# A change to a kernel

A Trainium2 kernel in raw Bass. Each change is traced through the code before it is run; then its result is given, and at the end why.

## The inputs

From the reference program:

~~~python
kernel_name = 'mk_adaln_d1_jaxref_r4_22f9aa'
~~~

The reference program's inputs, by name, type and shape:

~~~text
L0_attn_x: float32 [2, 1024, 512]
L0_attn_Wq: float32 [512, 512]
L0_attn_Wk: float32 [32, 512]
L0_attn_Wv: float32 [32, 512]
L0_attn_Wo: float32 [512, 512]
L0_attn_w_pre: float32 [512]
L0_attn_w_qn: float32 [32]
L0_attn_w_kn: float32 [32]
L0_ffn_router_weight: float32 [64, 512]
L0_ffn_e_bias: float32 [64]
L0_ffn_w_gate: float32 [64, 512, 176]
L0_ffn_w_up: float32 [64, 512, 176]
L0_ffn_w_down: float32 [64, 176, 512]
L0_ffn_sh_gate: float32 [512, 176]
L0_ffn_sh_up: float32 [512, 176]
L0_ffn_sh_down: float32 [176, 512]
L0_c: float32 [2, 512]
L0_wmod: float32 [512, 3072]
~~~

## The kernel

This version passes the check below. Parts that the changes do not touch are left out, as marked.

~~~python
import concourse.bass as bass
from concourse import mybir
from contextlib import ExitStack
B, S, D = 2, 1024, 512
H, HD = 16, 32
P = 128
NTOK = B * S
TPB = S // P
NT = NTOK // P
CH = 512
TPC = CH // P
QC = S // CH
KC = D // P
GH = 4
NG = H // GH
E, EI, TOPK, GROUPS, TOPG = 64, 176, 8, 8, 4
CAP = 2 * 1024 * TOPK // E
HALVES = CAP // P
NSLOT = E * CAP
ROUTED_SCALE = 2.5
LN_EPS, RMS_EPS = 1e-5, 1e-6
EXTRA = CAP
IA = 112
IB = EI - IA
NSH = NTOK // CAP
UNITS_B = sum(NG * 2 * TPC * (qc + 1) for qc in range(QC))
PVS_B = UNITS_B // 2
C_ID = 0
C_COS = P
C_SIN = C_COS + TPB * HD
C_EROW = C_SIN + TPB * HD
C_TRI = C_EROW + E
C_TRASH = C_TRI + GROUPS * GROUPS
NCONST = C_TRASH + TPB * TOPK
def build_program(nc, x, c_t, wmod, wq_t, wkv_t, wo_t, w_pre, w_qn, w_kn, router_t, e_bias,
                  gate_up, w_down, sh_gate_up, sh_down, consts, masks, tokids, slot_init, out):
    f32, f32r, bf16, i32 = mybir.dt.float32, mybir.dt.float32r, mybir.dt.bfloat16, mybir.dt.int32
    ALU, ACT, AX = mybir.AluOpType, mybir.ActivationFunctionType, mybir.AxisListType
    ds = bass.ds
    h2_dram = nc.dram_tensor("h2_dram", [NTOK + EXTRA, D + E], f32).ap()
    acc_dram = nc.dram_tensor("acc_dram", [NTOK + EXTRA, D], f32).ap()
    rows_dram = nc.dram_tensor("rows_dram", [B, 4 * D], f32).ap()
    slot_dram = nc.dram_tensor("slot_dram", [NSLOT + TPB * TOPK * P, 1], i32).ap()
    ctx = ExitStack()
    with ctx:
        def sem(name):
            return ctx.enter_context(nc.semaphore(name))
        def sb(where, name, shape, dt=f32):
            return where.enter_context(nc.sbuf_tensor(name, shape, dt))
# ... lines 50 to 96 left out
        RG = TPB * GROUPS
# ... lines 98 to 181 left out
        ps = ctx.enter_context(nc.psum_tensor("ps", [P, 8, 512], f32))
        def pair(n):
            return ps[:, 2 * n:2 * n + 2, :]
# ... lines 185 to 213 left out
        s_zero = sem("s_zero")
        s_rows, s_rows_out, s_gates = sem("s_rows"), sem("s_rows_out"), sem("s_gates")
        (s_var, s_rstd, s_xn, s_xT, s_hT, s_q, s_qk, s_square, s_rope, s_ms, s_rr, s_parts, s_pack, s_packT, s_mm,
         s_max, s_nmax, s_st, s_qT) = (sem("s_" + n) for n in (
             "var", "rstd", "xn", "xT", "hT", "q", "qk", "square", "rope", "ms", "rr", "parts", "pack", "packT", "mm",
             "max", "nmax", "st", "qT"))
        s_sc, s_exp, s_mask, s_pv, s_on, s_sq = (sem("s_" + n) for n in ("sc", "exp", "mask", "pv", "on", "sq"))
        (s_oss, s_oms, s_orstd, s_at, s_atd, s_var2, s_rstd2, s_h2, s_h2t, s_h2T, s_lg, s_ex, s_sel, s_pos,
         s_pay) = (sem("s_" + n) for n in (
             "oss", "oms", "orstd", "at", "atd", "var2", "rstd2", "h2", "h2t", "h2T", "lg", "ex", "sel", "pos",
             "pay"))
        s_T, s_xa, s_xd, s_gu, s_act, s_hidden, s_hh, s_hid, s_dn, s_ya, s_yd = (sem("s_e" + n) for n in (
            "T", "xa", "xd", "gu", "act", "hidden", "hh", "hid", "dn", "ya", "yd"))
        s_guh, s_gul, s_dh, s_dl, s_dp, s_shh, s_shl = (sem("s_" + n) for n in (
            "guh", "gul", "dh", "dl", "dp", "shh", "shl"))
        s_from, s_to, s_fin = sem("s_from"), sem("s_to"), sem("s_fin")
        s_ot = sem("s_ot")
        s_yfree = sem("s_yfree")
        s_step = sem("s_step")
        def hold(eng, semaphore, value):
            eng.wait_ge(semaphore, value)
            eng.sem_inc(s_step, 1)
        def xtile(t):
            return xres[:, ds(t, 1), :].rearrange("p a n -> p (a n)")
        def rows(b, tile):
            return tile[:, ds(b, 1), :].rearrange("p a n -> p (a n)")
        BESIDE = (TPC, TPC + 1)
        KEYS = NG * TPC
        MAXES = [sum(2 * H if j in BESIDE else H for j in range(i)) for i in range(TPB + 1)]
        def unit_of(b, qc, g, kt, pr):
            return b * UNITS_B + qc * (NG * 2 * TPC) + g * (2 * TPC * (qc + 1)) + (2 * kt + pr)
        def stack_bank(i, q4):
            return 7 - q4 % 2 if i in BESIDE else 5 + 2 * (q4 % 2)
        def beside(i, slot):
            return (i - TPC) * (H // 2) + slot // 2
        AT_PROJECT, AT_TURN, AT_LOGITS = 1, 5, 7
        OUT_BANKS = (4, 6, 2, 3)
        STORED = (TPC + TPC // 2, TPC // 2)
        SLOTTED = 16 * TPB * TOPK
        block = ctx.enter_context(nc.Block())
        @block.sync
        def _(sp):
            sp.dma_start(ct_s[:, :, :], c_t).then_inc(s_mod_in, 16)
            wv = wmod.rearrange("(c p) n -> p c n", p=P)
            xv = x.rearrange("(t p) n -> p t n", p=P)
            sp.dma_start(wmod_s[:, :, 0:2 * D], wv[:, :, 0:2 * D]).then_inc(s_mod_in, 16)
            for c in range(4):
                sp.dma_start(xres[:, 4 * c:4 * c + 4, :], xv[:, 4 * c:4 * c + 4, :]).then_inc(s_x, 16)
            for k in range(2):
                cols = slice((2 + 2 * k) * D, (4 + 2 * k) * D)
                sp.dma_start(wmod_s[:, :, cols], wv[:, :, cols]).then_inc(s_rows_in[k], 16)
            sp.dma_start(slot_dram[0:NSLOT, :].rearrange("(p s) c -> p (s c)", p=P), slot_init).then_inc(s_slot_init, 16)
            sp.wait_ge(s_rows, 1)
            sp.dma_start(rows_dram, mod_rows[:, :, :].rearrange("b n d -> b (n d)")).then_inc(s_rows_out, 16)
            sp.wait_ge(s_rows_out, 16)
            for b in range(B):
                sp.dma_start(mods[:, :, b, :], rows_dram[b, :].rearrange("(n d) -> n d", d=D).unsqueeze(0)
                             .to_broadcast([P, 4, D])).then_inc(s_gates, 16)
            sp.wait_ge(s_zero, 1)
            zeros = h2[:, :, :].rearrange("p a n -> p (a n)")
            sp.dma_start(h2_dram[NTOK:NTOK + EXTRA, :].rearrange("(t p) n -> p t n", p=P),
                         zeros[:, 0:D + E].unsqueeze(1).to_broadcast([P, EXTRA // P, D + E])).then_inc(s_init, 16)
            sp.dma_start(acc_dram.rearrange("(t p) n -> p t n", p=P),
                         zeros[:, 0:D].unsqueeze(1).to_broadcast([P, (NTOK + EXTRA) // P, D])).then_inc(s_init, 16)
            with sp.Fori(0, B) as b:
                with sp.Fori(0, TPC) as ii:
                    t = b * TPB + ii
# ... lines 281 to 293 left out
            def load_up(e, p):
                sp.dma_start(e_gu[p][:, :, :], gate_up[ds(e, 1), :, :, :].rearrange("a p c n -> p (a c) n"))\
                  .then_inc(s_wu[p], 16)
            def load_down(e, p):
                sp.dma_start(e_d[p][:, 0, :], w_down[ds(e, 1), 0:IA, :].rearrange("a i n -> (a i) n"))\
                  .then_inc(s_wd[p], 16)
                sp.dma_start(e_d[p][0:IB, 1, :], w_down[ds(e, 1), IA:EI, :].rearrange("a i n -> (a i) n"))\
                  .then_inc(s_wd[p], 16)
# ... lines 302 to 327 left out
        def _(pool):
            def inv_sqrt(dst, src, n):
                return pool.tensor_tensor(dst, src, mhalf[:, 0:n], ALU.pow)
            def fill_slots(ii):
                for j in range(TOPK):
                    pool.indirect_dma_start(
                        out=slot_dram, out_offset=bass.IndirectOffsetOnAxis(ap=idx8[:, ii, j:j + 1], axis=0),
                        in_=pay[:, ii:ii + 1], in_offset=None).then_inc(s_slot, 16)
# ... lines 336 to 341 left out
            def head_rms(b, i):
                hold(pool, s_ms, b * TPB + (i + 1))
                inv_sqrt(rr[:, :], ms[:, :], H + 1).then_inc(s_rr, 1)
            def tile_rstd(t, slot):
                hold(pool, s_var2, t + 1)
                inv_sqrt(rstd2[:, slot:slot + 1], ve2[:, slot:slot + 1], 1).then_inc(s_rstd2, 1)
            def causal(b, qc, g, kt):
                hold(pool, s_exp, unit_of(b, qc, g, kt, 0) + 4)
                dd = kt - TPC * qc
                tile = probs[:, kt % 2, :, dd * P:dd * P + P]
                pool.affine_select(out=tile, in_=tile, compare_op=ALU.is_ge, fill=0.0, base=0,
                                   pattern=[[0, GH], [1, P]], channel_multiplier=-1).then_inc(s_mask, 1)
            def row_rms(b, qc):
                hold(pool, s_oms, b * QC + (qc + 1))
                inv_sqrt(orstd[:, qc, :], oms[:, :], TPC).then_inc(s_orstd, 1)
            with pool.Fori(0, B) as b:
                head_rms(b, 0)
                hold(pool, s_pay, b + 1)
                for i in range(TPB):
                    if i + 1 < TPB:
                        head_rms(b, i + 1)
                    if i in BESIDE:
                        for k in range(beside(i, 0), beside(i, H)):
                            causal(b, 0, k // TPC, k % TPC)
                    if i == BESIDE[1]:
                        row_rms(b, 0)
                    fill_slots(i)
# ... lines 369 to 387 left out
            def gather(e, q):
                hold(pool, s_xd, e + (NSH - 1))
                pool.tensor_copy(from_ix[q][:, :], slots[:, ds(e * HALVES, HALVES)]).then_inc(s_from, 1)
                hold(pool, s_from, e + 1)
                for h in range(HALVES):
                    pool.indirect_dma_start(
                        out=xg[q % 2][:, h, :], out_offset=None, in_=h2_dram,
                        in_offset=bass.IndirectOffsetOnAxis(ap=from_ix[q][:, h:h + 1], axis=0)).then_inc(s_eg[q % 2], 16)
            def down_lo(e, p):
                hold(pool, s_dh, e + 1)
                pool.tensor_tensor(e_d_lo[p][:, :], e_d[p][:, 0, :], e_d_hi[p][0:IA, 0, :].bitcast(f32), ALU.subtract)\
                    .then_inc(s_dp, 1)
            def add_rows(e, q):
                pool.tensor_copy(to_ix[q][:, :], slots[:, ds(e * HALVES, HALVES)]).then_inc(s_to, 1)
                hold(pool, s_to, e + 1)
                hold(pool, s_ya, e + NSH + 1)
                hold(pool, s_yd, e + NSH + 1)
                pool.wait_ge(s_added, e * (16 * HALVES))
                pool.sem_inc(s_yfree, 1)
                for h in range(HALVES):
                    pool.indirect_dma_start(
                        out=acc_dram, out_offset=bass.IndirectOffsetOnAxis(ap=to_ix[q][:, h:h + 1], axis=0),
                        in_=y[q % 2][:, h, :], in_offset=None, compute_op=ALU.add).then_inc(s_added, 16)
# ... lines 411 to 427 left out
        def _(act):
# ... lines 429 to 441 left out
            def modulate(b, i):
                t = b * TPB + i
                hold(act, s_xT, t + 1)
                hold(act, s_q, b * TPB + max(i - 1, 0))
                for cc in range(KC):
                    last = act.activation(hT[:, i % 2, cc, :], ps[:, 6, cc * P:(cc + 1) * P], ACT.Identity,
                                          bias=mcol[:, 0, cc, ds(b, 1)], scale=mcol[:, 1, cc, ds(b, 1)])
                last.then_inc(s_hT, 1)
            def project(b, i):
                t = b * TPB + i
                hold(act, s_rope, t)
                hold(act, s_on, b * (QC * NG))
                act.wait_ge(s_q, t + 1)
                act.activation(qk[:, 0:H, :], ps[:, 6 if i - 2 in BESIDE else 4, :].rearrange("p (h d) -> p h d", d=HD), ACT.Copy)
                act.activation(qk[:, H, :], ps[:, 7, 0:HD], ACT.Copy)
                act.activation(v_sb[:, i, :], ps[:, 7, HD:2 * HD], ACT.Copy).then_inc(s_qk, 1)
                act.wait_ge(s_qk, t + 1)
                act.activation(sq[:, :, :], qk[:, :, :], ACT.Square).then_inc(s_square, 1)
            def pack(b, i):
                t = b * TPB + i
                act.wait_ge(s_pack, t + 1)
                act.activation(qpT[:, :, :], ps[:, 6 if i in BESIDE else 5, :].rearrange("p (g t) -> p g t", t=P), ACT.Copy)
                act.activation(kT[:, i * P:i * P + P], ps[:, 7, 0:P], ACT.Copy)
                for j in range(GH):
                    r = slice(HD * j, HD * j + HD)
                    last = act.activation(kpad[r, j, i * P:i * P + P], ps[r, 7, P:2 * P], ACT.Copy)
                last.then_inc(s_packT, 1)
            def stack(b, i):
                ii = i % TPC
                for q4 in range(NG):
                    act.wait_ge(s_st, (b * TPB + i) * NG + q4 + 1)
                    act.activation(qT[:, GH * q4:GH * q4 + GH, ii * P:ii * P + P],
                                   ps[:, stack_bank(i, q4), :].rearrange("p (g t) -> p g t", t=P), ACT.Copy)\
                       .then_inc(s_qT, 1)
            act.wait_ge(s_modv, 1)
            act.wait_ge(s_rows_out, 16)
            act.sem_inc(s_exp, 2)
            def exponentials_of(b, qc, g, kt, buffers):
                off = max(0, kt - TPC * qc) * P
                pv = b * PVS_B + qc * (NG * TPC) + g * (TPC * (qc + 1)) + kt
                hold(act, s_pv, pv + 1)
                for pr in range(2):
                    hold(act, s_sc, unit_of(b, qc, g, kt, pr) + 1)
                    act.activation(probs[:, kt % 2, 2 * pr:2 * pr + 2, off:CH],
                                   pair(buffers[pr])[:, :, off:CH], ACT.Exp).then_inc(s_exp, 1)
            def exponentials(b, qc):
                with act.Fori(0, NG) as g:
                    for kt in range(TPC * (qc + 1)):
                        exponentials_of(b, qc, g, kt, (0, 1))
                        if kt == AT_TURN + 1:
                            rows_T(b * TPB + g, 6, 0, b * TPB + g)
            def rows_T(t, bank, slot, routed):
                hold(act, s_lg, routed)
                act.wait_ge(s_h2t, t + 1)
                act.activation(h2T[:, slot, :, :], ps[:, bank, :].rearrange("p (c t) -> p c t", t=P), ACT.Copy)\
                   .then_inc(s_h2T, 1)
            with act.Fori(0, B) as b:
                hold(act, s_wts_out, b * 16)
                modulate(b, 0)
                modulate(b, 1)
                project(b, 0)
                modulate(b, 2)
                project(b, 1)
                for i in range(TPB):
                    pack(b, i)
                    if i in BESIDE:
                        for k in range(beside(i, 0), beside(i, H)):
                            exponentials_of(b, 0, k // TPC, k % TPC, (0, 0))
                    if i + 2 < TPB:
                        project(b, i + 2)
                    if i + 3 < TPB:
                        modulate(b, i + 3)
                    if i == BESIDE[1]:
                        stack(b, i - 1)
                    if i != BESIDE[0]:
                        stack(b, i)
                exponentials(b, 1)
                for ii in range(TPC):
                    rows_T(b * TPB + (TPC + ii), ii % 2, ii % 2, b * TPB + (TPC + max(ii - 1, 0)))
                hold(act, s_lg, (b + 1) * TPB)
                act.activation(ex[:, :, :], ps[:, 7, :].rearrange("p (t e) -> p t e", e=E), ACT.Exp,
                               scale=-1.0).then_inc(s_ex, 1)
            flat = "p a n -> p (a n)"
            def rows_hi(n, p):
                hold(act, s_gu, n + 1)
                act.wait_ge(s_T, n + 3)
                act.activation(x_hi[p][:, :, :].rearrange(flat), pair(0).rearrange(flat), ACT.Copy).then_inc(s_xa, 1)
            def gates(n, p):
                hold(act, s_hidden, n + 1)
                act.wait_ge(s_gu, n + 3)
                act.activation(gact_a[p][:, :], ps[0:IA, 2 + p, 0:CAP], ACT.Silu)
                act.activation(gact_b[p][:, :], ps[0:IB, 4 + p, 0:CAP], ACT.Silu).then_inc(s_act, 1)
            def hidden_hi(n, p):
                hold(act, s_dn, n + 1)
                act.wait_ge(s_hidden, n + 3)
                act.activation(hid_hi[p][0:IA, 0, :], hid[:, 0, :], ACT.Copy)
                for r in range(2):
                    last = act.activation(hid_hi[p][r * IB:(r + 1) * IB, 1, :], hid[0:IB, 1, :], ACT.Copy)
                last.then_inc(s_hh, 1)
            def split_down(hi, whole):
                act.activation(hi[0:IA, 0, :], whole[:, 0, :], ACT.Copy)
                return act.activation(hi[0:IB, 1, :], whole[0:IB, 1, :], ACT.Copy)
            def up_hi(e, p, loads):
                hold(act, s_gu, e + (NSH + 1))
                hold(act, s_wu[p], loads * 16)
                act.activation(e_gu_hi[p][:, :, :].rearrange(flat), e_gu[p][:, :, :].rearrange(flat), ACT.Copy)\
                   .then_inc(s_guh, 1)
            def down_hi(e, p, loads):
                hold(act, s_dn, e + (NSH + 1))
                hold(act, s_wd[p], loads * 32)
                split_down(e_d_hi[p], e_d[p]).then_inc(s_dh, 1)
# ... lines 553 to 558 left out
            hidden_hi(0, 0)
            def step(n, p):
                gates(n + 1, 1 - p)
                rows_hi(n + 2, p)
                hidden_hi(n + 1, 1 - p)
            with act.Fori(0, NSH // 2 - 1) as i:
                for p in range(2):
                    step(i * 2 + p, p)
            up_hi(0, 0, 1)
            step(NSH - 2, 0)
            up_hi(1, 1, 1)
            down_hi(0, 0, 1)
            step(NSH - 1, 1)
            def weighted(e, p):
                hold(act, s_yfree, e)
                hold(act, s_dn, e + NSH + 3)
                act.activation(y[p][:, 0, :], ps[:, 6, :], ACT.Copy,
                               scale=weight[:, ds(e * HALVES, 1)]).then_inc(s_ya, 1)
            with act.Fori(0, E // 2 - 1) as i:
                for p in range(2):
                    e = i * 2 + p
                    up_hi(e + 2, p, i + 2)
                    down_hi(e + 1, 1 - p, i + (1 + p))
                    step(e + NSH, p)
                    weighted(e, p)
            down_hi(E - 1, 1, E // 2)
# ... lines 585 to 588 left out
            ov = out.rearrange("(t p) n -> p t n", p=P)
            for c in range(NT // TPC):
                act.wait_ge(s_fin, c + 1)
                act.dma_start(ov[:, TPC * c:TPC * c + TPC, :], xres[:, TPC * c:TPC * c + TPC, :]).then_inc(s_out, 16)
        @block.tensor
        def _(pe):
            pe.wait_ge(s_silu, 1)
            for m in range(2):
                for cc in range(KC):
                    for k in range(KC):
                        col = (m * KC + cc) * B
                        last = pe.matmul(ps[:, 0, col:col + B], wmod_s[:, k, m * D + cc * P:m * D + (cc + 1) * P],
                                         silu_c[:, k, :], start=(k == 0), stop=(k == KC - 1))
            last.then_inc(s_mod, 1)
            for n, m in enumerate((2, 3, 4, 5)):
                pe.wait_ge(s_rows_in[n // 2], 16)
                for k in range(KC):
                    last = pe.matmul(ps[0:B, 1 + n, :], silu_c[:, k, :], wmod_s[:, k, m * D:(m + 1) * D],
                                     start=(k == 0), stop=(k == KC - 1))
                last.then_inc(s_mod, 1)
            pe.wait_ge(s_small, 112)
            pe.wait_ge(s_weights, 64)
            pe.wait_ge(s_ready, 2)
            pe.sem_inc(s_pv, 2)
            def turn_x(b, i):
                t = b * TPB + i
                pe.wait_ge(s_hT, t)
                pe.wait_ge(s_xn, t + 1)
                for cc in range(KC):
                    last = pe.transpose(ps[:, 6, cc * P:(cc + 1) * P], xn[:, i % 2, cc * P:(cc + 1) * P], ident)
                last.then_inc(s_xT, 1)
            def project(b, i, step):
                t = b * TPB + i
                cc = step % KC
                if step == 0:
                    pe.wait_ge(s_hT, t + 1)
                if step < KC:
                    pe.matmul(ps[:, 6 if i - 2 in BESIDE else 4, :], hT[:, i % 2, cc, :], wq[:, cc, :], start=(cc == 0), stop=(cc == KC - 1))
                else:
                    last = pe.matmul(ps[:, 7, 0:2 * HD], hT[:, i % 2, cc, :], wkv[:, cc, :],
                                     start=(cc == 0), stop=(cc == KC - 1))
                    if step == 2 * KC - 1:
                        last.then_inc(s_q, 1)
            def pack(b, i):
                t = b * TPB + i
                pe.wait_ge(s_parts, t + 1)
                pe.wait_ge(s_qk, t + min(2, TPB - i))
                pe.wait_ge(s_qT, (t - 1 if i == BESIDE[1] else t) * NG)
                if i == BESIDE[1]:
                    pe.wait_ge(s_hT, t + 3)
                pe.transpose(ps[:, 7, 0:P], ks[:, :], ident)
                pe.transpose(ps[:, 7, P:2 * P], kh4[:, :, :].rearrange("p j d -> p (j d)"), ident)
                for g in range(NG):
                    last = pe.transpose(ps[:, 6 if i in BESIDE else 5, g * P:(g + 1) * P],
                                        qh[:, GH * g:GH * g + GH, :].rearrange("p j d -> p (j d)"), ident)
                last.then_inc(s_pack, 1)
            def row_max(b, i):
                t = b * TPB + i
                pe.wait_ge(s_packT, t + 1)
                width = (i + 1) * P
                step = 2 if width <= 512 else 1
                reduced = b * MAXES[TPB] + MAXES[i]
                for h in range(H):
                    if i < TPB - 2 and h % 2:
                        project(b, i + 2, h // 2)
                    query, heads_k = qpT[:, h // GH, :], kpad[:, h % GH, :]
                    if i in BESIDE:
                        pe.wait_ge(s_max, reduced + max(2 * h - 1, 0))
                        pe.matmul(ps[:, 2, :], query, heads_k[:, 0:512], start=True, stop=True).then_inc(s_mm, 1)
                        pe.wait_ge(s_max, reduced + 2 * h)
                        pe.matmul(ps[:, 3, 0:width - 512], query, heads_k[:, 512:width], start=True, stop=False)
                        last = ps[:, 3, width - P - 512:width - 512]
                    else:
                        buf = h // step
                        if h % step == 0:
                            pe.wait_ge(s_max, reduced + max(buf - 1, 0) * step)
                        flat = pair(buf % 2).rearrange("p a n -> p (a n)")
                        at = (h % step) * 512
                        for lo in range(0, width, 512):
                            hi = min(lo + 512, width)
                            pe.matmul(flat[:, at + lo:at + hi], query, heads_k[:, lo:hi], start=True, stop=(hi < width))
                        last = flat[:, at + width - P:at + width]
                    pe.matmul(last, ident_b[:, :], bias_b[:, :], start=False, stop=True).then_inc(s_mm, 1)
                    if i in BESIDE:
                        k = beside(i, h)
                        scores(b, 0, k // TPC, k % TPC, h % 2, 0, 2)
                        behind = k - 2 + h % 2
                        if behind >= 0:
                            (values if h % 2 else sums)(b, 0, behind // TPC, behind % TPC)
            def stack(b, i):
                t = b * TPB + i
                pe.wait_ge(s_nmax, t + 1)
                if i < TPB - 2:
                    pe.wait_ge(s_qk, t + (4 if i == BESIDE[0] else 3))
                if i == BESIDE[0]:
                    pe.wait_ge(s_hT, t + 4)
                if i == BESIDE[1]:
                    pe.wait_ge(s_qT, t * NG)
                for q4 in range(NG):
                    if q4 >= 2:
                        pe.wait_ge(s_qT, t * NG + (q4 - 1))
                    for j in range(GH):
                        last = pe.transpose(ps[:, stack_bank(i, q4), j * P:(j + 1) * P], qs[:, i % 2, GH * q4 + j, :], ident)
                    last.then_inc(s_st, 1)
            def scores(b, qc, g, kt, pr, buffer, free):
                off = max(0, kt - TPC * qc) * P
                hold(pe, s_exp, unit_of(b, qc, g, kt, pr) + free)
                for jj in range(2):
                    last = pe.matmul(ps[:, 2 * buffer + jj, off:CH], kT[:, kt * P:kt * P + P],
                                     qT[:, ds(g * GH + (2 * pr + jj), 1), off:CH], start=True, stop=True)
                last.then_inc(s_sc, 1)
            def accumulate(qc, kt, bank, left):
                off = max(0, kt - TPC * qc) * P
                for j in range(GH):
                    last = pe.matmul(ps[HD * j:HD * j + HD, bank, off:CH], left, probs[:, kt % 2, j, off:CH],
                                     start=(kt == 0), stop=(kt == TPC * (qc + 1) - 1))
                return last
            def values(b, qc, g, kt):
                if kt == 0:
                    pe.wait_ge(s_on, b * (QC * NG) + qc * NG + g)
                if kt >= TPC * qc:
                    pe.wait_ge(s_mask, b * (QC * NG * TPC) + qc * (NG * TPC) + g * TPC + (kt - TPC * qc + 1))
                else:
                    pe.wait_ge(s_exp, unit_of(b, qc, g, kt, 0) + 4)
                accumulate(qc, kt, 4, v_sb[:, kt, :])
            def sums(b, qc, g, kt):
                accumulate(qc, kt, 5, ones[:, :]).then_inc(s_pv, 1)
            def attend(b):
                kts = 2 * TPC
                hold(pe, s_qT, (b + 1) * (TPB * NG))
                with pe.Fori(0, NG) as g:
                    for kt in range(kts):
# ... lines 721 to 734 left out
            def square_sums(b, qc):
                pe.wait_ge(s_sq, b * (QC * NG) + (qc + 1) * NG)
                for ii in range(TPC):
                    last = pe.matmul(ps[:, 5 * qc, ii:ii + 1], osq[:, ii * P:ii * P + P], ones[:, 0:1],
                                     start=True, stop=True)
                last.then_inc(s_oss, 1)
            def out_project(rows_t, bank):
                for g in range(NG):
                    last = pe.matmul(ps[:, bank, :], rows_t[:, g, :], wo[:, g, :], start=(g == 0), stop=(g == NG - 1))
                last.then_inc(s_at, 1)
            def turn(t, bank, slot):
                pe.wait_ge(s_h2, t + 1)
                for cc in range(KC):
                    last = pe.transpose(ps[:, bank, cc * P:(cc + 1) * P], h2[:, slot, cc * P:(cc + 1) * P], ident)
                last.then_inc(s_h2t, 1)
            def logits(t, i, slot):
                pe.wait_ge(s_h2T, t + 1)
                for cc in range(KC):
                    last = pe.matmul(ps[:, 7, ds(i * E, E)], h2T[:, slot, cc, :], rw[:, cc, :],
                                     start=(cc == 0), stop=(cc == KC - 1))
                last.then_inc(s_lg, 1)
            def finish_chunk(b):
                for ii in range(TPC):
                    out_project(oT[:, 1, :, ii * P:ii * P + P], OUT_BANKS[ii])
                for ii in range(TPC):
                    turn(b * TPB + (TPC + ii), ii % 2, ii % 2)
                    if ii:
                        logits(b * TPB + (TPC + ii - 1), TPC + ii - 1, (ii - 1) % 2)
                logits(b * TPB + (TPB - 1), TPB - 1, 1)
            def count(b):
                pe.wait_ge(s_sel, b + 1)
                for i in range(TPB):
                    dst = ps[:, 7, i * E:(i + 1) * E]
                    pe.matmul(dst, ones_b[:, :], seen_b[:, :], start=True, stop=False)
                    for before in range(i):
                        pe.matmul(dst, ones_b[:, :], sel_b[:, before, :], start=False, stop=False)
                    last = pe.matmul(dst, upper_b[:, :], sel_b[:, i, :], start=False, stop=True)
                last.then_inc(s_pos, 1)
            with pe.Fori(0, B) as b:
                turn_x(b, 0)
                turn_x(b, 1)
                pe.wait_ge(s_pay, b + 1)
                for step in range(2 * KC):
                    project(b, 0, step)
                turn_x(b, 2)
                pe.wait_ge(s_qk, b * TPB + 1)
                for step in range(2 * KC):
                    project(b, 1, step)
                for i in range(TPB):
                    pack(b, i)
                    row_max(b, i)
                    if i + 3 < TPB:
                        if i in BESIDE:
                            pe.wait_ge(s_qk, b * TPB + (i + 3))
                        turn_x(b, i + 3)
                    if i == BESIDE[1]:
                        sums(b, 0, NG - 1, TPC - 2)
                        values(b, 0, NG - 1, TPC - 1)
                        sums(b, 0, NG - 1, TPC - 1)
                        stack(b, i - 1)
                    if i != BESIDE[0]:
                        stack(b, i)
                    if i == BESIDE[1]:
                        square_sums(b, 0)
                attend(b)
                square_sums(b, 1)
                finish_chunk(b)
                count(b)
            pe.sem_inc(s_T, 2)
            pe.sem_inc(s_gu, 2)
            pe.sem_inc(s_dn, 2)
            def turn_rows(n, p, arrived, loads):
                pe.wait_ge(s_xa, n)
                pe.wait_ge(s_xd, n)
                pe.wait_ge(arrived[p], loads * 32)
                for cc in range(KC):
                    for h in range(HALVES):
                        col = (cc % 2) * CAP + h * P
                        last = pe.transpose(ps[:, cc // 2, col:col + P], xg[p][:, h, cc * P:(cc + 1) * P], ident)
                last.then_inc(s_T, 1)
            def up(n, p, w_hi, w_lo):
                pe.wait_ge(s_hidden, n + 1)
                pe.wait_ge(s_xa, n + 1)
                both = (ps[:, 4 + p, 0:CAP], IA, 2 * IB)
                gate = (ps[0:IA, 2 + p, 0:CAP], 0, IA)
                upper = (ps[0:IA, 2 + p, CAP:2 * CAP], IA + 2 * IB, IA)
                parts = ((w_hi, x_hi[p]), (w_lo, x_hi[p]), (w_hi, x_lo[p]))
                def products(to, k):
                    dst, col, wide = to
                    w, rows_t = parts[k]
                    for cc in range(KC):
                        last = pe.matmul(dst, w[:, cc, col:col + wide], rows_t[:, cc, :],
                                         start=(k == 0 and cc == 0), stop=(k == 2 and cc == KC - 1))
                    return last
                for to in (both, gate):
# ... lines 830 to 837 left out
            def down(n, p, w_hi, w_lo):
                pe.wait_ge(s_hid, n + 1)
                pe.wait_ge(s_ya, n)
                pe.wait_ge(s_yd, n)
                products = ((hid_hi[p][0:IA, 0, :], w_hi[0:IA, 0, :]), (hid_hi[p][:, 1, :], w_hi[:, 1, :]),
                            (hid_hi[p][0:IA, 0, :], w_lo[:, :]), (hid_lo[p][0:IA, 0, :], w_hi[0:IA, 0, :]),
                            (hid_lo[p][:, 1, :], w_hi[:, 1, :]))
                for h in range(HALVES):
                    for k, (left, w) in enumerate(products):
                        last = pe.matmul(ps[:, 6 + h, :], left[:, h * P:(h + 1) * P], w, start=(k == 0),
                                         stop=(k == len(products) - 1))
                last.then_inc(s_dn, 1)
# ... lines 850 to 859 left out
            def expert_up(e, p):
                pe.wait_ge(s_gul, e + 1)
                up(e + NSH, p, e_gu_hi[p], e_gu_lo[p])
            def expert_down(e, p):
                pe.wait_ge(s_dl, e + 1)
                pe.wait_ge(s_dp, e + 1)
                down(e + NSH, p, e_d_hi[p], e_d_lo[p])
# ... lines 867 to 882 left out
        def _(dve):
# ... lines 884 to 914 left out
            dve.wait_ge(s_weights, 64)
            for cc in range(KC):
                dve.tensor_scalar(wo[:, cc, :], wo[:, cc, :], wpre[:, cc:cc + 1], None, ALU.mult)
            for n in range(4):
                dve.wait_ge(s_mod, n + 2)
# ... lines 920 to 922 left out
                elif n == 2:
                    dve.tensor_scalar(dst, src, 1.0, None, ALU.add)
                else:
                    dve.drain()
                    dve.tensor_scalar(gate_t[:, :], src, 0.0, 0.5, ALU.is_ge, ALU.subtract)
                    dve.drain()
                    dve.scalar_tensor_tensor(gate_a[:, :], gate_t[:, :], 2.0, src, ALU.mult, ALU.mult)
                    dve.drain()
                    dve.tensor_scalar(gate_a[:, :], gate_a[:, :], 0.25, 2.0, ALU.max, ALU.mult)
                    dve.drain()
                    dve.tensor_tensor(dst, gate_t[:, :], gate_a[:, :], ALU.mult)
            dve.drain()
            dve.sem_inc(s_rows, 1)
            dve.sem_inc(s_ready, 1)
            def normalise(b, i):
                dve.wait_ge(s_xT, b * TPB + max(i - 1, 0))
                t = b * TPB + i
                dve.tensor_scalar(xn[:, i % 2, :], xtile(t), mv[:, ds(t, 1), 0], rstd[:, ds(t, 1)],
                                  ALU.subtract, ALU.mult).then_inc(s_xn, 1)
            def rotate(b, i):
                t = b * TPB + i
                half = HD // 2
                shape = [P, H + 1, half]
                dve.drain()
                dve.wait_ge(s_qk, t + 1)
                dve.tensor_tensor(t1[:, :, :], qk[:, :, :], cos[:, i, :].unsqueeze(1).to_broadcast([P, H + 1, HD]), ALU.mult)
                dve.tensor_tensor(t2[:, :, 0:half], qk[:, :, half:HD],
                                  sin[:, i, 0:half].unsqueeze(1).to_broadcast(shape), ALU.mult)
                dve.tensor_tensor(t2[:, :, half:HD], qk[:, :, 0:half],
                                  sin[:, i, half:HD].unsqueeze(1).to_broadcast(shape), ALU.mult)
                dve.wait_ge(s_square, t + 1)
                dve.reduce_sum(ssq[:, :], sq[:, :, :], AX.X).then_inc(s_rope, 1)
                dve.drain()
                dve.tensor_scalar(ms[:, :], ssq[:, :], 1.0 / HD, RMS_EPS, ALU.mult, ALU.add).then_inc(s_ms, 1)
                dve.tensor_tensor(qr[:, :, :], t1[:, :, :], t2[:, :, :], ALU.add)
            def split(b, i):
                t = b * TPB + i
                q_parts = qs[:, i % 2, :, :]
                dve.wait_ge(s_rr, t + 1)
                dve.tensor_tensor(t2[:, :, :], qr[:, :, :], rr[:, :].unsqueeze(2).to_broadcast([P, H + 1, HD]), ALU.mult)
                dve.drain()
                dve.wait_ge(s_st, (b * TPB + max(i - 1, 0)) * NG)
                dve.tensor_copy(q_parts[:, :, 0:HD].bitcast(f32r), t2[:, 0:H, :])
                dve.tensor_copy(q_parts[:, :, HD:2 * HD].bitcast(f32r), t2[:, 0:H, :])
                dve.tensor_tensor(t1[:, H, :], t2[:, H, :], wkq[:, :], ALU.mult)
                dve.drain()
                dve.wait_ge(s_pack, t)
                dve.tensor_copy(qh[:, :, :].bitcast(f32r), t2[:, 0:H, :])
                dve.tensor_copy(ks[:, 0:HD].bitcast(f32r), t1[:, H, :])
                dve.tensor_copy(ks[:, 2 * HD:3 * HD].bitcast(f32r), t1[:, H, :])
                dve.tensor_copy(kh4[:, :, :].bitcast(f32r), t1[:, H, :].unsqueeze(1).to_broadcast([P, GH, HD]))
                dve.tensor_tensor(q_parts[:, :, 2 * HD:3 * HD].bitcast(f32r), t2[:, 0:H, :], q_parts[:, :, 0:HD],
                                  ALU.subtract)
                dve.drain()
                dve.tensor_tensor(ks[:, HD:2 * HD].bitcast(f32r), t1[:, H, :], ks[:, 0:HD], ALU.subtract)\
                   .then_inc(s_parts, 1)
            def row_max(b, i):
                t = b * TPB + i
                q_parts = qs[:, i % 2, :, :]
                width = (i + 1) * P
                step = 2 if width <= 512 else 1
                reduced = b * MAXES[TPB] + MAXES[i]
                for h in range(0, H, step):
                    if h == 12 and i + 3 < TPB:
                        normalise(b, i + 3)
                    if i in BESIDE:
                        k = beside(i, h) - 2
                        if h % 2 and k >= 0 and k % TPC == TPC - 1:
                            divide(b, 0, k // TPC)
                        for half, n in enumerate((512, width - 512)):
                            dve.wait_ge(s_mm, reduced + (2 * h + half + 1))
                            dve.tensor_reduce(nmax[:, half, h:h + 1], ps[:, 2 + half, 0:n], AX.X, ALU.max, negate=True)\
                               .then_inc(s_max, 1)
                    else:
                        dve.wait_ge(s_mm, reduced + (h + step))
                        buf = pair(h // step % 2)
                        scores = buf[:, :, 0:width] if step == 2 else buf.rearrange("p a n -> p (a n)")[:, 0:width]
                        dve.tensor_reduce(nmax[:, 0, h:h + step], scores, AX.X, ALU.max, negate=True).then_inc(s_max, step)
                dve.drain()
                if i in BESIDE:
                    dve.tensor_tensor(nmax[:, 0, :], nmax[:, 0, :], nmax[:, 1, :], ALU.min)
                    dve.drain()
                dve.tensor_copy(q_parts[:, :, 3 * HD].bitcast(f32r), nmax[:, 0, :])
                dve.drain()
                dve.tensor_tensor(q_parts[:, :, 3 * HD + 1].bitcast(f32r), nmax[:, 0, :], q_parts[:, :, 3 * HD],
                                  ALU.subtract).then_inc(s_nmax, 1)
            def begin_squares(b, qc):
                dve.wait_ge(s_oss, b * QC + qc)
                dve.memset(osq[:, :], 0.0)
                dve.drain()
            def divide(b, qc, g):
                kts = TPC * (qc + 1)
                dve.wait_ge(s_pv, b * PVS_B + qc * (NG * TPC) + g * kts + (kts + 2))
                dve.reciprocal(scratch[:, :], ps[:, 5, :])
                dve.drain()
                row = oT[:, qc, ds(g, 1), :].rearrange("p a n -> p (a n)")
                dve.tensor_tensor(row, ps[:, 4, :], scratch[:, :], ALU.mult).then_inc(s_on, 1)
                dve.drain()
                dve.tensor_tensor(scratch[:, :], row, row, ALU.mult)
                dve.drain()
                dve.tensor_tensor(osq[:, :], osq[:, :], scratch[:, :], ALU.add).then_inc(s_sq, 1)
                dve.drain()
            def mean_square(b, qc):
                dve.wait_ge(s_oss, b * QC + (qc + 1))
                dve.tensor_scalar(oms[:, :], ps[:, 5 * qc, 0:TPC], 1.0 / D, RMS_EPS, ALU.mult, ALU.add)\
                   .then_inc(s_oms, 1)
# ... lines 1029 to 1044 left out
            def shift(b, qc, ii, slot):
                t = b * TPB + (ii + qc * TPC)
                row = h2[:, slot, :]
                dve.wait_ge(s_rstd2, t + 1)
                dve.wait_ge(s_init, 32)
                dve.wait_ge(s_h2_out[slot], (b * STORED[slot] + (ii if qc == 0 else TPC * (1 - slot) + ii // 2)) * 16)
                dve.wait_ge(s_h2t, b * TPB + (ii if qc == 0 else TPC + max(ii - 1, 0)))
                dve.tensor_scalar(row, xtile(t), mv2[:, slot, 0:1], rstd2[:, slot:slot + 1], ALU.subtract, ALU.mult)
                dve.drain()
                dve.tensor_tensor(row, row, rows(b, cscale), ALU.mult)
                dve.drain()
                dve.tensor_tensor(row, row, rows(b, sbias), ALU.add).then_inc(s_h2, 1)
# ... lines 1057 to 1116 left out
                dve.tensor_scalar(wsum[:, :], wsum[:, :], 1e-20, None, ALU.add)
                dve.drain()
                dve.reciprocal(wrec[:, :], wsum[:, :])
                dve.drain()
                dve.scalar_tensor_tensor(wts[:, :, :], wts[:, :, :], ROUTED_SCALE,
                                         wrec[:, :].unsqueeze(2).to_broadcast(all_e), ALU.mult, ALU.mult).then_inc(s_wts, 1)
                dve.wait_ge(s_pos, b + 1)
                pos = ps[:, 7, :].rearrange("p (t e) -> p t e", e=E)
                dve.tensor_copy(seen_b[:, :], seen[:, :])
                dve.tensor_scalar(hv[:, :, :], pos, float(P), 1.0 - P * P, ALU.is_ge, ALU.mult)
                dve.scalar_tensor_tensor(valid[:, :, :], pos, float(CAP), sel[:, :, :], ALU.is_lt, ALU.mult)
                dve.drain()
                dve.scalar_tensor_tensor(key[:, :, :], pos, float(P), hv[:, :, :], ALU.mult, ALU.add)
                dve.drain()
                dve.tensor_tensor(key[:, :, :], key[:, :, :], erow.unsqueeze(1).to_broadcast(all_e), ALU.add)
                dve.drain()
                dve.tensor_tensor(key[:, :, :], key[:, :, :], valid[:, :, :], ALU.mult)
                dve.drain()
                for ii in range(TPB):
                    dve.max(key8[:, ii, :], key[:, ii, :])
                dve.drain()
                dve.wait_ge(s_slot, (b + 1) * SLOTTED)
                dve.tensor_copy(pay[:, :], tokid[:, ds(b * TPB, TPB)])
                dve.scalar_tensor_tensor(miss8[:, :, :], key8[:, :, :], 0.0, trash, ALU.is_equal, ALU.mult)
                dve.drain()
                dve.scalar_tensor_tensor(idx8[:, :, :], key8[:, :, :], -1.0, miss8[:, :, :], ALU.add, ALU.add)\
                   .then_inc(s_pay, 1)
            dve.wait_ge(s_rstd, 1)
            with dve.Fori(0, B) as b:
                normalise(b, 0)
                normalise(b, 1)
                rotate(b, 0)
                normalise(b, 2)
                dve.drain()
                for i in range(TPB):
                    split(b, i)
                    if i + 1 < TPB:
                        rotate(b, i + 1)
                    if i == BESIDE[0]:
                        begin_squares(b, 0)
                    row_max(b, i)
                    if i == BESIDE[1]:
                        divide(b, 0, NG - 1)
                        mean_square(b, 0)
                begin_squares(b, 1)
                with dve.Fori(0, NG) as g:
                    residual(b, 0, g, 6, 0)
                    shift(b, 0, g, 0)
                    divide(b, 1, g)
                mean_square(b, 1)
                residual(b, 1, 0, OUT_BANKS[0], 0)
                for ii in range(TPC):
                    if ii + 1 < TPC:
                        residual(b, 1, ii + 1, OUT_BANKS[ii + 1], (ii + 1) % 2)
                    shift(b, 1, ii, ii % 2)
                route(b)
            dve.drain()
            for p in range(2):
                dve.memset(hid_lo[p][IB:2 * IB, 1, :].bitcast(f32), 0.0)
            dve.drain()
            dve.sem_inc(s_hidden, 2)
            flat = "p a n -> p (a n)"
            def lo_part(dst, whole, hi):
                return dve.tensor_tensor(dst[:, :, :].rearrange(flat), whole[:, :, :].rearrange(flat),
                                         hi[:, :, :].bitcast(f32).rearrange(flat), ALU.subtract)
            def rows_lo(n, p):
                dve.wait_ge(s_xa, n + 1)
                lo_part(x_lo[p], pair(0), x_hi[p]).then_inc(s_xd, 1)
            def hidden(n, p):
                dve.wait_ge(s_hh, n)
                dve.wait_ge(s_act, n + 1)
                dve.tensor_tensor(hid[:, 0, :], gact_a[p][:, :], ps[0:IA, 2 + p, CAP:2 * CAP], ALU.mult)
                dve.tensor_tensor(hid[0:IB, 1, :], gact_b[p][:, :], ps[IB:2 * IB, 4 + p, 0:CAP], ALU.mult)\
                   .then_inc(s_hidden, 1)
            def hidden_lo(n, p):
                dve.wait_ge(s_hh, n + 1)
                dve.tensor_tensor(hid_lo[p][0:IA, 0, :], hid[:, 0, :], hid_hi[p][0:IA, 0, :].bitcast(f32), ALU.subtract)
                dve.tensor_tensor(hid_lo[p][0:IB, 1, :], hid[0:IB, 1, :], hid_hi[p][0:IB, 1, :].bitcast(f32), ALU.subtract)\
                   .then_inc(s_hid, 1)
                dve.drain()
            def up_lo(e, p):
                dve.wait_ge(s_guh, e + 1)
                lo_part(e_gu_lo[p], e_gu[p], e_gu_hi[p]).then_inc(s_gul, 1)
            def down_lo(e, p):
                dve.wait_ge(s_dh, e + 1)
                dve.tensor_tensor(e_d_hi[p][IB:2 * IB, 1, :], e_d[p][0:IB, 1, :], e_d_hi[p][0:IB, 1, :].bitcast(f32),
                                  ALU.subtract)\
                   .then_inc(s_dl, 1)
            def take_weights(e, p):
                dve.wait_ge(s_xa, e + (NSH + 1))
                dve.tensor_copy(weight[:, ds(e * HALVES, HALVES)], xg[p][:, :, ds(e + D, 1)].rearrange("p h a -> p (h a)"))
            def step(n, p, expert=None):
                hidden(n + 1, 1 - p)
                if expert is not None:
                    take_weights(expert, p)
                rows_lo(n + 2, p)
                hidden_lo(n + 1, 1 - p)
            def shared_out(n, p, b):
                dve.wait_ge(s_dn, n + 3)
                for h, done in enumerate((s_ya, s_yd)):
                    dve.tensor_tensor(y[p][:, h, :], ps[:, 6 + h, :], b, ALU.mult).then_inc(done, 1)
                dve.drain()
                for h in range(HALVES):
                    xt = xtile(n * HALVES + h)
                    dve.tensor_tensor(xt, xt, y[p][:, h, :], ALU.add)
                dve.drain()
# ... lines 1223 to 1231 left out
            with dve.Fori(0, NSH // 2 - 1) as i:
                for p in range(2):
                    n = i * 2 + p
                    step(n, p)
                    shared_out(n, p, rows(i // (NSH // 2 // B), gb))
            up_lo(0, 0)
            step(NSH - 2, 0, 0)
            shared_out(NSH - 2, 0, gb[:, B - 1, :])
            up_lo(1, 1)
            down_lo(0, 0)
            step(NSH - 1, 1, 1)
            shared_out(NSH - 1, 1, gb[:, B - 1, :])
            def weighted(e, p):
                dve.wait_ge(s_yfree, e)
                dve.wait_ge(s_dn, e + NSH + 3)
                dve.tensor_scalar(y[p][:, 1, :], ps[:, 7, :], weight[:, ds(e * HALVES + 1, 1)], None,
                                  ALU.mult).then_inc(s_yd, 1)
            with dve.Fori(0, E // 2 - 1) as i:
                for p in range(2):
                    e = i * 2 + p
                    up_lo(e + 2, p)
                    down_lo(e + 1, 1 - p)
                    step(e + NSH, p, e + 2)
                    weighted(e, p)
            down_lo(E - 1, 1)
# ... lines 1257 to 1260 left out
            for c in range(NT // TPC):
                dve.wait_ge(s_fin_in[c], 16)
                part = fin_acc[:, c, :, :]
                dve.tensor_tensor(part, part, gb[:, c // QC, :].unsqueeze(1).to_broadcast([P, TPC, D]), ALU.mult)
                dve.drain()
                xc = xres[:, TPC * c:TPC * c + TPC, :]
                dve.tensor_tensor(xc, xc, part, ALU.add).then_inc(s_fin, 1)
def shape_constants(np):
    p = np.arange(P)
# ... lines 1270 to 1287 left out
def kernel(**inputs):
# ... lines 1289 to 1318 left out
    args = [nc.dram_tensor(f"in_{n}", v.shape, mybir.dt.from_np(v.dtype), kind="ExternalInput").ap()
            for n, v in arrays.items()]
    out = nc.dram_tensor("out", (NTOK, D), mybir.dt.float32, kind="ExternalOutput").ap()
# ... lines 1322 to 1325 left out
~~~

## The check

Each version is built for the chip and then run in the instruction-level simulator with its race detector on. The run must end, and the outputs must be finite and agree with the reference within bounds. A version can fail by a data race, a semaphore race, a deadlock, NaN or inf, wrong values, a read of memory that it has not written, or a refusal by the build. The simulator fills memory that was never written with NaN and refuses most reads of bytes that still belong to an earlier tile.

## Change 1, to the kernel above

~~~diff
--- before.py
+++ after.py
@@ -244,6 +244,8 @@
             return b * UNITS_B + qc * (NG * 2 * TPC) + g * (2 * TPC * (qc + 1)) + (2 * kt + pr)
         def stack_bank(i, q4):
             return 7 - q4 % 2 if i in BESIDE else 5 + 2 * (q4 % 2)
+        EARLY, LATER = (1, 2, 3, 4, 5, 7), (0, 1, 2, 6)
+        PRODUCTS = ((0, 0), (0, 1), (1, 0), (0, 2), (1, 1), (0, 3), (1, 2), (1, 3))
         def beside(i, slot):
             return (i - TPC) * (H // 2) + slot // 2
         AT_PROJECT, AT_TURN, AT_LOGITS = 1, 5, 7
@@ -507,13 +509,15 @@
                     if i in BESIDE:
                         for k in range(beside(i, 0), beside(i, H)):
                             exponentials_of(b, 0, k // TPC, k % TPC, (0, 0))
+                    if i - 1 in LATER:
+                        stack(b, i - 1)
                     if i + 2 < TPB:
                         project(b, i + 2)
                     if i + 3 < TPB:
                         modulate(b, i + 3)
                     if i == BESIDE[1]:
                         stack(b, i - 1)
-                    if i != BESIDE[0]:
+                    if i != BESIDE[0] and i not in LATER:
                         stack(b, i)
                 exponentials(b, 1)
                 for ii in range(TPC):
@@ -619,10 +623,12 @@
                 last.then_inc(s_xT, 1)
             def project(b, i, step):
                 t = b * TPB + i
-                cc = step % KC
+                part, cc = PRODUCTS[step]
                 if step == 0:
                     pe.wait_ge(s_hT, t + 1)
-                if step < KC:
+                if (part, cc) == (1, 0) and i - 3 in LATER:
+                    pe.wait_ge(s_qT, (t - 2) * NG)
+                if part == 0:
                     pe.matmul(ps[:, 6 if i - 2 in BESIDE else 4, :], hT[:, i % 2, cc, :], wq[:, cc, :], start=(cc == 0), stop=(cc == KC - 1))
                 else:
                     last = pe.matmul(ps[:, 7, 0:2 * HD], hT[:, i % 2, cc, :], wkv[:, cc, :],
@@ -633,7 +639,7 @@
                 t = b * TPB + i
                 pe.wait_ge(s_parts, t + 1)
                 pe.wait_ge(s_qk, t + min(2, TPB - i))
-                pe.wait_ge(s_qT, (t - 1 if i == BESIDE[1] else t) * NG)
+                pe.wait_ge(s_qT, (t - 1 if i == BESIDE[1] or i - 1 in LATER else t) * NG)
                 if i == BESIDE[1]:
                     pe.wait_ge(s_hT, t + 3)
                 pe.transpose(ps[:, 7, 0:P], ks[:, :], ident)
@@ -649,8 +655,6 @@
                 step = 2 if width <= 512 else 1
                 reduced = b * MAXES[TPB] + MAXES[i]
                 for h in range(H):
-                    if i < TPB - 2 and h % 2:
-                        project(b, i + 2, h // 2)
                     query, heads_k = qpT[:, h // GH, :], kpad[:, h % GH, :]
                     if i in BESIDE:
                         pe.wait_ge(s_max, reduced + max(2 * h - 1, 0))
@@ -675,6 +679,10 @@
                         behind = k - 2 + h % 2
                         if behind >= 0:
                             (values if h % 2 else sums)(b, 0, behind // TPC, behind % TPC)
+                    if h == 1 and i - 1 in LATER:
+                        stack(b, i - 1)
+                    if i < TPB - 2 and h % 2:
+                        project(b, i + 2, h // 2)
             def stack(b, i):
                 t = b * TPB + i
                 pe.wait_ge(s_nmax, t + 1)
@@ -682,7 +690,7 @@
                     pe.wait_ge(s_qk, t + (4 if i == BESIDE[0] else 3))
                 if i == BESIDE[0]:
                     pe.wait_ge(s_hT, t + 4)
-                if i == BESIDE[1]:
+                if i == BESIDE[1] or i - 1 in LATER:
                     pe.wait_ge(s_qT, t * NG)
                 for q4 in range(NG):
                     if q4 >= 2:
@@ -792,7 +800,7 @@
                         values(b, 0, NG - 1, TPC - 1)
                         sums(b, 0, NG - 1, TPC - 1)
                         stack(b, i - 1)
-                    if i != BESIDE[0]:
+                    if i != BESIDE[0] and i not in LATER:
                         stack(b, i)
                     if i == BESIDE[1]:
                         square_sums(b, 0)
@@ -958,6 +966,7 @@
             def split(b, i):
                 t = b * TPB + i
                 q_parts = qs[:, i % 2, :, :]
+                dve.drain()
                 dve.wait_ge(s_rr, t + 1)
                 dve.tensor_tensor(t2[:, :, :], qr[:, :, :], rr[:, :].unsqueeze(2).to_broadcast([P, H + 1, HD]), ALU.mult)
                 dve.drain()
@@ -982,9 +991,12 @@
                 width = (i + 1) * P
                 step = 2 if width <= 512 else 1
                 reduced = b * MAXES[TPB] + MAXES[i]
+                dve.drain()
                 for h in range(0, H, step):
                     if h == 12 and i + 3 < TPB:
                         normalise(b, i + 3)
+                    if h == 12 and i + 1 in EARLY:
+                        split(b, i + 1)
                     if i in BESIDE:
                         k = beside(i, h) - 2
                         if h % 2 and k >= 0 and k % TPC == TPC - 1:
@@ -1147,9 +1159,9 @@
                 normalise(b, 1)
                 rotate(b, 0)
                 normalise(b, 2)
-                dve.drain()
                 for i in range(TPB):
-                    split(b, i)
+                    if i not in EARLY:
+                        split(b, i)
                     if i + 1 < TPB:
                         rotate(b, i + 1)
                     if i == BESIDE[0]:
~~~

### Trace

1. The hunks, in order.
- Constants: EARLY=(1,2,3,4,5,7), LATER=(0,1,2,6) and the PRODUCTS order table.
- ACT loop: `stack(b, i - 1)` after pack(i) when i-1 is in LATER; the old place is dropped for LATER (qT, banks 5/7, s_st, s_qT).
- PE project: the q products (bank 4 or 6) and kv products (bank 7) interleave; a new s_qT wait at (1, 0).
- PE pack: a weaker s_qT wait when i-1 is in LATER.
- PE row_max: project moves after the matmuls of the head; stack(i-1) enters at h == 1.
- PE stack: a wait on s_qT for i = 1, 2, 3, 7 as well as 5.
- PE main loop: LATER stacks dropped.
- DVE: split and row_max begin with a drain; split(i+1) runs at h == 12 of row_max(i) (qs, qh, ks, kh4, t1, t2); the loop skips early splits and the drain before the loop goes.

2. PRODUCTS holds parts 0 and 1, each with cc 0, 1, 2, 3 in rising order. Each group starts at cc=0, stops at cc=3, and step 7 is (1,3), so `step == 2 * KC - 1` still marks the last kv product and also follows every q product. Two open groups lie in different banks (4 or 6, and 7), and the Trainium skill's PSUM page confines the clearing of written bits to the output's own bank. Accumulation holds.

3. Are all stacks issued once and in the same order on both engines? PE: stack 0 in row_max(1), 1 in row_max(2), 2 in row_max(3), 3 after row_max(3), 4 and 5 at i=5, 6 in row_max(7), 7 after it. ACT: iteration 1 gives 0, 2 gives 1, 3 gives 2 then 3, 5 gives 4 then 5, 7 gives 6 then 7. The counts `(b * TPB + i) * NG + q4 + 1` match, 32 per batch.

4. Bank 7 and bank 5 at pack. pack(1) now waits s_qT >= 0; stack(0) has not been issued, and project(2), the last user of bank 7, is drained by s_qk >= 3. pack(2) waits 4, so stack(0) is copied out; pack(3) waits 8; pack(4) waits 16; pack(5) waits 16; pack(6) and pack(7) wait 24. Each covers every stack issued before that pack.

5. Can stack(i-1) overwrite packed data? It follows `pe.wait_ge(s_packT, t + 1)` of row_max(i), so ACT has read banks 5 and 7. For kv data in bank 7, stack(0) waits s_qk >= 3, stack(1) 4, stack(2) 5: the last project issued by then is 2, 3, 4. stack(6) has s_qk >= 8 from pack(6). Within a stack, q4=2 and 3 wait for banks 5 and 7 to be copied.

6. Can project's kv products hit stack data in bank 7? project(3) at h=5 of row_max(1) waits s_qT >= (3-2)*4 = 4, stack(0) complete. project(4) waits 8, project(5) waits 12. project(2), 6 and 7 have no such wait: no stack precedes project(2) in the batch, and pack(4) waited 16 before project(6). At a new batch, PE waits s_pay before project(0), so bank 7 has been read by route's pos reads; project(1) waits s_qk >= b*8+1. Closed, also for part 0: pack(i) waits s_qk for project(i+1), which frees bank 4.

7. Adjacent stacks: stack(3) after row_max(3) waits s_qT >= 12, stack(7) waits 28, stacks 1 and 2 wait 4 and 8. stack(6) relies on pack(6)'s 24. Bank 6 at BESIDE: pack(4)'s s_qT >= 16 still implies modulate(6), because ACT runs modulate(6) before stack(3). turn_x(7) still waits s_qk >= 7 after project(6).

8. Does the ACT/PE order form a cycle? Trip i=1: PE row_max(1) needs ACT pack(1), done first. Stack(0) needs s_nmax >= 1 and s_qk >= 3 (ACT iteration 0), then the s_qT increments of ACT stack(0), which follows pack(1) at once. The bank 7 wait is met by the same ACT stack, before ACT project(3) waits for s_q. Trip 3: stack(2), project(5), modulate(6), stack(3) on ACT; PE runs stack(2), project(5), turn_x(6), stack(3). The orders agree. Trip 7: pack, stack 6, stack 7 on both.

9. Can DVE stall in early split? h=12 is visited with step 1 and step 2. split(1) in row_max(0): s_rr >= 2 from Pool head_rms(1), fed by rotate(1) before row_max(0); s_st >= 0; s_pack >= 1. split(2) in row_max(1): s_st >= 4, PE's stack(0) at h=1, which needs only row_max(0)'s s_nmax from DVE. split(4) needs 12, split(5) 16, split(7) 24; all are issued by PE without DVE's later reductions. Pool iteration 4 does head_rms(5) before its causal calls, and iteration 6's head_rms(7) follows row_rms(0), fed by mean_square before row_max(6).

10. Are buffers overwritten early? split(i+1) writes qs[(i+1)%2], last read by stack(i-1), covered by s_st >= 4i. qh, ks, kh4 were read by pack(i), covered by s_pack >= i+1. Row_max(i)'s tail writes the other qs slot. At batch 1, split(0) and split(1) both wait s_st >= 32. Pool's rr is rewritten only after the next rotate's s_ms, which follows the split. Pack(i+1) sees the new data through s_parts, with a drain between the qh, kh4 and ks copies and the incrementing write.

11. DVE same-engine order: the Trainium skill's VectorE page warns that program order does not make a read-after-write safe. qr is written last in rotate; row_max's and split's drains precede the read. t1 and t2, overwritten after split's reads, are guarded by rotate's opening drain. nmax, overwritten by row_max(7) with no rotate between, is guarded by the new drain. The removed drain is replaced by split(0)'s.

12. Could divide's scratch disturb early results? Its allocation is left out. Divide in row_max(4) falls at h=11, before split(5), and ends in a drain; in row_max(5) at h=3 and 11, after s_mm shows pack(5) done. Split(6), which would straddle divide(3), is not early. The live qr already spanned row_max before the change.

13. Moving project later in the head delays only s_q. modulate(i+3) asks s_q >= b*8+i+2, already met from row_max(i-1), and the scores of BESIDE wait on s_exp, which ACT produces before project(i+2). No cycle follows.

14. No fault is found. The riskiest access is the kv product into bank 7 behind a delayed stack; it is closed by `pe.wait_ge(s_qT, (t - 2) * NG)`. Remaining risk lies in unseen allocations. The forecast is a pass.

Verdict before the run: it passes the check (chance of passing: 85 in 100).

### Result

The version passed the check.

## Why change 1 passed

A near version failed with a data race:

~~~text
PsumBankConflict: PSUM bank conflict (core 0): PE WRITE(ps) and the earlier Activation READ(ps) both use PSUM bank 5, partitions 0-31, and nothing orders them: the earlier instruction is Activation instruction #183 and engine PE is only synchronized with Activation instructions through #182.
Prior Instruction I-1829 : ACT Activation wait:S[s_st]>=R[Activation_tmp_1826] out=[dt.float32r@qT_set+4352:[[8192, 128], [512, 4], [1, 128]]] in=[dt.float32@ps_set+2560:[[4096, 128], [1, 512]], 0, 1, 0] func=ActivationFunctionType.Copy  update:S[s_qT]++1
[cut]
~~~

From that version to this one:

~~~diff
--- before.py
+++ after.py
@@ -691,5 +691,5 @@
                 if i == BESIDE[0]:
                     pe.wait_ge(s_hT, t + 4)
-                if i == BESIDE[1]:
+                if i == BESIDE[1] or i - 1 in LATER:
                     pe.wait_ge(s_qT, t * NG)
                 for q4 in range(NG):
~~~

The change could most easily break at PSUM bank 5 between two neighbouring stacks. In the kernel before, pack(7) waited `s_qT` for t * NG = 28 (batch 0), which covered stack(6). Now `i - 1 in LATER` lowers that wait to 24, stack(6) is issued inside `row_max(7)` at `h == 1`, and stack(7) follows that row_max.

Inside stack(6) the quarter q4=3 waits only for 24 + 2 = 26, so PE knows of the copies of q4=0 and q4=1, but not of q4=2 from bank 5. Row_max(7) issues no project, so the wait in `project` does not help, and `s_nmax` comes from DVE. The line `if i == BESIDE[1] or i - 1 in LATER:` with `pe.wait_ge(s_qT, t * NG)` asks for 28 before stack(7) writes bank 5.

The near version lacks that condition. Its message names the ACT copy from `ps_set+2560` = 5 * 512, to `qT_set+4352` = 2 * 2048 + 2 * 128, so q4=2 and ii=2, with PE synchronized one instruction short. The PE write is likely stack(7), q4=0: for stack(3), the 12 awaited in `project(5)` already covers stack(2).

The rule is in the message and the PSUM page: two engines may not touch one bank and quadrant unordered.

On a chip. No chip run of this version is shown, and a pass in the simulator leaves that open.

The trace in hindsight. The forecast was right. Step 7 decided it: "stack(7) waits 28" is exactly the wait missing from the near version. Step 14 instead named the `project` wait in bank 7 as the riskiest; that wait guards stacks 0, 1 and 2, and does not reach stack(6). Steps 12 and 14 rest in part on allocations left out (`scratch` among them); the pass settles for the simulator that these do no harm there. It also settles the doubts about cycles in steps 8, 9 and 13 for this run.

To carry over. When a consumer's semaphore wait is weakened because a PSUM bank's writer moves later, check that the next writer of the same bank waits for every copy of the moved one, especially in the last trip, where a wait elsewhere such as `project`'s no longer occurs.
